# A change to a kernel

A Trainium2 kernel in raw Bass. Each change is traced through the code before it is run; then its result is given, and at the end why.

## The inputs

From the reference program:

~~~python
kernel_name = 'mk_gnn_ffn_d4_gnn_r16_832aa2'
~~~

The reference program's inputs, by name, type and shape:

~~~text
x: float32 [3125, 256]
src: int32 [50000]
dst: int32 [50000]
edge_type_16: int32 [50000]
edge_weight1: float32 [50000, 1]
L0_gnn_W1_l: float32 [256, 256]
L0_gnn_b1: float32 [256]
L0_gnn_W1_r: float32 [256, 256]
L0_gnn_W2_l: float32 [256, 256]
L0_gnn_b2: float32 [256]
L0_gnn_W2_r: float32 [256, 256]
L0_ffn_gamma: float32 [256]
L0_ffn_beta: float32 [256]
L0_ffn_Wr: float32 [256, 8]
L0_ffn_br: float32 [8]
L0_ffn_W1: float32 [8, 256, 512]
L0_ffn_b1: float32 [8, 512]
L0_ffn_W2: float32 [8, 512, 256]
L0_ffn_b2: float32 [8, 256]
L1_gnn_weight: float32 [8, 256, 256]
L1_gnn_w_comp: float32 [16, 8]
L1_gnn_h_bias: float32 [256]
L1_gnn_loop_weight: float32 [256, 256]
L1_ffn_gate_w: float32 [256, 8]
L1_ffn_gate_b: float32 [8]
L1_ffn_w1: float32 [8, 256, 1024]
L1_ffn_b1: float32 [8, 1024]
L1_ffn_w2: float32 [8, 1024, 256]
L1_ffn_b2: float32 [8, 256]
L2_gnn_W: float32 [256, 256]
L2_gnn_att: float32 [4, 128]
L2_ffn_Wg: float32 [256, 8]
L2_ffn_bg: float32 [8]
L2_ffn_W1: float32 [8, 256, 512]
L2_ffn_b1: float32 [8, 512]
L2_ffn_W2: float32 [8, 512, 256]
L2_ffn_b2: float32 [8, 256]
L3_gnn_W1: float32 [256, 256]
L3_gnn_al1: float32 [4, 64]
L3_gnn_ar1: float32 [4, 64]
L3_gnn_b1: float32 [256]
L3_gnn_W2: float32 [256, 256]
L3_gnn_al2: float32 [4, 64]
L3_gnn_ar2: float32 [4, 64]
L3_gnn_b2: float32 [256]
L3_ffn_sW1: float32 [256, 256]
L3_ffn_sb1: float32 [256]
L3_ffn_sW2: float32 [256, 128]
L3_ffn_sb2: float32 [128]
L3_ffn_sW3: float32 [128, 256]
L3_ffn_sb3: float32 [256]
L3_ffn_eW1: float32 [4, 256, 128]
L3_ffn_eb1: float32 [4, 128]
L3_ffn_eW2: float32 [4, 128, 64]
L3_ffn_eb2: float32 [4, 64]
L3_ffn_eW3: float32 [4, 64, 256]
L3_ffn_eb3: float32 [4, 256]
L3_ffn_gW: float32 [256, 4]
L3_ffn_gb: float32 [4]
~~~

## The kernel

This version passes the check below. Parts that the changes do not touch are left out, as marked.

~~~python
from contextlib import ExitStack
import concourse.bass as bass
from concourse import mybir
F32 = mybir.dt.float32
BF16 = mybir.dt.bfloat16
I32 = mybir.dt.int32
ALU = mybir.AluOpType
ACT = mybir.ActivationFunctionType
AX = mybir.AxisListType.X
P = 128
N = 3125
NT = -(-N // P)
NP = NT * P
TAIL = N - (NT - 1) * P
D = 256
KD = D // P
E = 50000
EP, EC = 125, 400
GS = 256
GC = GS // P
NG = (E - NT) // GS + NT
R = 16
NB = 8
HEADS = 4
HC = D // HEADS
TW = D + HEADS
U = 5
NI = NT // U
RING = 4
EPS = 1e-5
FAR = -1.0e30
FLT_MAX = 3.4028234663852886e38
assert EP * EC == E and NT % U == 0 and NG % RING == 0
class Stage:
    def __init__(self, nc, name):
        self.nc, self.name, self.sems, self.ctx = nc, name, [], ExitStack()
    def sb(self, name, shape, dt=F32):
        return self.ctx.enter_context(self.nc.sbuf_tensor(f"{self.name}_{name}", shape, dt))
    def ps(self, name, shape, dt=F32):
        return self.ctx.enter_context(self.nc.psum_tensor(f"{self.name}_{name}", shape, dt))
    def sem(self, name):
        self.sems.append(self.nc.alloc_semaphore(f"{self.name}_{name}"))
        return self.sems[-1]
    def block(self):
        return self.blocks.enter_context(self.nc.Block())
    def __enter__(self):
        self.blocks = ExitStack()
        return self
    def __exit__(self, *failed):
        self.blocks.close()
        self.nc.clear_and_free_semaphores(self.sems)
        self.nc.all_engine_barrier()
        self.ctx.close()
class Own:
    def __init__(self, eng, sem):
        self.eng, self.sem, self.total, self.base, self.n = eng, sem, 0, 0, 0
    def loop(self, i, per):
        self.total += self.n
        self.n, self.base, self.per = 0, self.total + i * per, per
    def end(self, count):
        assert self.n == self.per, (self.n, self.per)
        self.total += count * self.per
        self.base, self.n = self.total, 0
    def step(self, ins):
        ins.then_inc(self.sem, 1)
        self.n += 1
        self.eng.wait_ge(self.sem, self.base + self.n)
# ... lines 68 to 72 left out
    m.slots = nc.dram_tensor("slots", (NG * GS, 4), I32).ap()
# ... lines 74 to 87 left out
        hot = st.sb("hot", [EP, EC, NT])
# ... lines 89 to 106 left out
        block = st.block()
# ... lines 108 to 196 left out
        block = st.block()
# ... lines 198 to 214 left out
def norm(nc, m, name, source, table=None, scale_shift=None):
# ... lines 216 to 223 left out
        block = st.block()
# ... lines 225 to 266 left out
def over_tiles(nc, m, name, sources, weights, width, bias, epilogue, prologue=None, per=(1, 1), XT=None,
               transposed=(), store=None, scalar_step=None, extra=None):
    S = len(sources)
    K = S * KD
    with Stage(nc, name) as st:
        rows = st.sb("rows", [P, U, S * D])
# ... lines 273 to 275 left out
        turned = st.ps("turned", [P, 2, 512])
        total = st.ps("total", [P, 2, 512])
        own, loaded, rows_in, turned_in, cols_in, total_in, taken = (
            st.sem(n) for n in ("own", "loaded", "rows_in", "turned_in", "cols_in", "total_in", "taken"))
# ... lines 280 to 283 left out
        st.post, st.posted, st.stored = post, posted, stored
        block = st.block()
# ... lines 286 to 350 left out
        def _(pe):
# ... lines 352 to 357 left out
            def product(t, s):
# ... lines 359 to 379 left out
def flat(buf, t):
    return buf[:, bass.ds(t, 1), :].rearrange("p a d -> p (a d)")
# ... lines 382 to 385 left out
def over_edges(nc, m, name, table, column, weighted=False):
    width = D if weighted else TW
    with Stage(nc, name) as st:
        slot = st.sb("slot", [P, RING, GC, 4], I32)
        got = st.sb("got", [P, RING, GC, TW])
        hot = st.sb("hot", [P, RING, GC, P])
        agg = st.ps("agg", [P, RING, 512])
        slot_in = [st.sem(f"slot_in{s}") for s in range(RING)]
        rows_in = [st.sem(f"rows_in{s}") for s in range(RING)]
        own, hot_in, summed, added, turn, cleared = (st.sem(n) for n in ("own", "hot_in", "summed", "added", "turn", "cleared"))
        block = st.block()
        @block.sync
        def _(sp):
            slots = m.slots.rearrange("(c p) w -> p c w", p=P)
# ... lines 400 to 404 left out
        def _(gp):
            gp.wait_ge(cleared, 1)
            with gp.Fori(0, NG // RING) as i:
                for s in range(RING):
                    gp.wait_ge(slot_in[s], i * 16 + 16)
                    gp.sem_inc(turn)
                    for k in range(GC):
                        gp.indirect_dma_start(out=got[:, s, k, 0:D], out_offset=None, in_=table,
                                              in_offset=bass.IndirectOffsetOnAxis(ap=slot[:, s, k, column:column + 1], axis=0)
                                              ).then_inc(rows_in[s], 16)
        @block.vector
        def _(v):
# ... lines 417 to 421 left out
            with v.Fori(0, NG // RING) as i:
                window = []
# ... lines 424 to 475 left out
def gates(nc, m, name, experts, kind):
    with Stage(nc, name) as st:
        shape = [P, NT, experts]
        iota = st.sb("iota", [P, experts])
# ... lines 480 to 482 left out
        own, counted, asked, raised = (st.sem(n) for n in ("own", "counted", "asked", "raised"))
        block = st.block()
# ... lines 485 to 490 left out
        def _(v):
            me = Own(v, own)
            def spread(ap):
                return ap.unsqueeze(2).broadcast_to(shape)
            def exp():
                v.sem_inc(asked)
                asks[0] += 1
                v.wait_ge(raised, asks[0])
# ... lines 499 to 537 left out
def add_biases(nc, m, name, biases, gated=None):
    count = sum(b.shape[0] for b in biases)
    with Stage(nc, name) as st:
        b = st.sb("b", [count, D])
        gate = st.sb("gate", [P, U, count])
        turned = st.ps("turned", [P, U, P])
        total = st.ps("total", [P, U, 512])
        cold = st.sb("cold", [count, U, P])
        own, loaded, gate_in, turned_in, cold_in, total_in = (
            st.sem(n) for n in ("own", "loaded", "gate_in", "turned_in", "cold_in", "total_in"))
        block = st.block()
        @block.sync
        def _(sp):
            at = 0
# ... lines 552 to 580 left out
def bias_columns(nc, m, name, vectors, out):
    count = sum(x.shape[0] * x.shape[1] // P for x in vectors)
    with Stage(nc, name) as st:
        rows = st.sb("rows", [count, P])
        turned = st.ps("turned", [P, count])
        loaded, turned_in, copied = st.sem("loaded"), st.sem("turned_in"), st.sem("copied")
        block = st.block()
        @block.sync
        def _(sp):
            at = 0
# ... lines 591 to 603 left out
def experts_over_all(nc, m, name, w1, w2):
    count, _, H = w1.shape
    MB = H // P
    WIDE = U * P
    HALF = WIDE // 2
# ... lines 609 to 611 left out
    with Stage(nc, name) as st:
# ... lines 613 to 621 left out
        block = st.block()
# ... lines 623 to 631 left out
        def _(pe):
            def first(i, n):
# ... lines 634 to 636 left out
                for q in range(MB * 2):
                    mb, half = divmod(q, 2)
                    c = (i * UNITS + n) * MB * 2 + q
                    at = sp * WIDE + half * HALF
# ... lines 641 to 662 left out
        def _(a):
            a.sem_inc(act_in, HB)
            a.sem_inc(out_in, 2 * U)
            with a.Fori(0, count // RINGE) as i:
                for n in range(UNITS):
# ... lines 668 to 672 left out
                    for q in range(MB * 2):
                        mb, half = divmod(q, 2)
                        a.wait_ge(hid_in, (i * UNITS + n) * MB * 2 + q + 1)
                        nc.scalar.activation(act[:, n % 2, mb, half * HALF:(half + 1) * HALF], hid[:, q % HB, 0:HALF], ACT.Gelu,
                                             bias=b1s[:, n // NI, mb:mb + 1]).then_inc(act_in, 1)
# ... lines 678 to 693 left out
def relations(nc, m, name, bases, comp, table):
    PAIRS = R // 2
    BANKS = 4
    with Stage(nc, name) as st:
# ... lines 698 to 700 left out
        rows = st.sb("rows", [P, U, D])
        cols = st.sb("cols", [P, U, KD, P])
        outs = st.sb("outs", [P, U, R, D])
        turned = st.ps("turned", [P, 2, 512])
        total = st.ps("total", [P, BANKS, 512])
        own, loaded, mixed, rows_in, turned_in, cols_in, total_in, by_act, by_dve = (
            st.sem(n) for n in ("own", "loaded", "mixed", "rows_in", "turned_in", "cols_in", "total_in", "by_act", "by_dve"))
        outs_free, stored = st.sem("outs_free"), [st.sem(f"stored{s}") for s in range(U)]
        block = st.block()
# ... lines 710 to 750 left out
        def _(a):
            with a.Fori(0, NI) as i:
# ... lines 753 to 756 left out
                for s in range(U):
# ... lines 758 to 761 left out
                    for j in range(0, PAIRS, 2):
                        a.wait_ge(total_in, t * PAIRS + j + 1)
                        nc.scalar.copy(outs[:, s, 2 * j:2 * j + 2, :].rearrange("p r d -> p (r d)"), total[:, j % BANKS, :]).then_inc(by_act, 1)
        @block.tensor
        def _(pe):
            pe.wait_ge(mixed, 1)
            def turn(t, s):
                pe.wait_ge(rows_in, t + 1)
# ... lines 770 to 773 left out
                ins.then_inc(turned_in, 1)
            def product(t, s):
# ... lines 776 to 796 left out
        me.step(v.scalar_tensor_tensor(out=flat(m.X, t), in0=tmp[:, s, :], scalar=0.0, in1=flat(m.X, t), op0=ALU.max, op1=ALU.add))
    return epilogue
def take_places(nc, m, name, capacity, room):
    EX = 8
    with Stage(nc, name) as st:
        shape = [P, NT, EX]
        hot, ahead, excl = (st.sb(n, shape) for n in ("hot", "ahead", "excl"))
        zeros = st.sb("zeros", [P, NT])
        iota_e, node = st.sb("iota_e", [P, EX]), st.sb("node", [P, NT])
        pos, expert, kept, lost, rowf, spare = (st.sb(n, [P, NT]) for n in ("pos", "expert", "kept", "lost", "rowf", "spare"))
        sums = st.ps("sums", [P, 2, 512])
        own, counted, asked, summed = (st.sem(n) for n in ("own", "counted", "asked", "summed"))
        block = st.block()
# ... lines 810 to 816 left out
        def _(pe):
            pe.wait_ge(asked, 1)
            nc.tensor.matmul(sums[:, 0, 0:NT * EX], m.earlier[:, :], hot[:, :, :].rearrange("p t e -> p (t e)"), start=True, stop=True)
            nc.tensor.matmul(sums[:, 1, 0:NT * EX], m.ones[:, :], hot[:, :, :].rearrange("p t e -> p (t e)"), start=True, stop=True).then_inc(summed, 1)
# ... lines 821 to 853 left out
def clear_rows(nc, name, table, count):
    with Stage(nc, name) as st:
        per = count // P
        zeros = st.sb("zeros", [P, per * D])
        made, out = st.sem("made"), st.sem("out")
        block = st.block()
# ... lines 860 to 863 left out
        def _(sp):
            sp.wait_ge(made, 1)
            sp.dma_start(table[0:count, :].rearrange("(p t) d -> p (t d)", p=P), zeros[:, :]).then_inc(out, 16)
            sp.wait_ge(out, 16)
def experts_with_room(nc, m, name, taken_rows, made_rows, w1, w2, b2, room):
    count, _, H = w1.shape
    MB = H // P
    RT = room // P
    B = 2
    HB, YB = 3, 2
    with Stage(nc, name) as st:
        rows = st.sb("rows", [P, B, RT, D])
# ... lines 876 to 882 left out
        turned = st.ps("turned", [P, KD, 512])
        hid = st.ps("hid", [P, HB, 512])
        out = st.ps("out", [P, YB, 512])
        w_in = [st.sem(f"w_in{u}") for u in range(B)]
        stored = [st.sem(f"stored{u}") for u in range(B)]
        own, outs_free, done, turned_in, cols_in, hid_in, act_in, out_in, out_taken = (
            st.sem(n) for n in ("own", "outs_free", "done", "turned_in", "cols_in", "hid_in", "act_in", "out_in", "out_taken"))
        block = st.block()
        @block.sync
        def _(sp):
            def load(e, u):
                sp.wait_ge(done, e + 1)
                sp.dma_start(rows[:, u, :, :], taken_rows[bass.ds(e * room, room), :].rearrange("(t p) d -> p t d", p=P)).then_inc(w_in[u], 16)
                sp.dma_start(w1s[:, u, :, :], w1[bass.ds(e, 1)].rearrange("a (k p) h -> p (a k) h", p=P)).then_inc(w_in[u], 16)
                sp.dma_start(w2s[:, u, :, :], w2[bass.ds(e, 1)].rearrange("a (k p) d -> p (a k) d", p=P)).then_inc(w_in[u], 16)
                sp.dma_start(b2s[:, u, :], b2[bass.ds(e, 1), :]).then_inc(w_in[u], 16)
# ... lines 899 to 902 left out
        def _(gp):
            with gp.Fori(0, count // B) as i:
                for u in range(B):
                    e = i * B + u
                    gp.wait_ge(out_taken, YB + e * RT + RT)
                    gp.dma_start(made_rows[bass.ds(e * room, room), :].rearrange("(t p) d -> p t d", p=P), outs[:, u, :, :]).then_inc(stored[u], 16)
# ... lines 909 to 911 left out
        def _(pe):
            with pe.Fori(0, count // B) as i:
                for u in range(B):
# ... lines 915 to 919 left out
                    ins.then_inc(turned_in, 1)
# ... lines 921 to 935 left out
        def _(a):
            a.sem_inc(act_in, HB - 1)
            with a.Fori(0, count // B) as i:
                for u in range(B):
                    e = i * B + u
                    nc.scalar.copy(b1s[:, u, :], m.B1[:, bass.ds(e * MB, MB)]).then_inc(own, 1)
                    a.wait_ge(own, e + 1)
                    a.wait_ge(turned_in, e + 1)
                    nc.scalar.copy(cols[:, u, :, :].rearrange("p k n -> p (k n)"), turned[:, :, 0:room].rearrange("p k n -> p (k n)")).then_inc(cols_in, 1)
                    for mb in range(MB):
                        a.wait_ge(hid_in, e * MB + mb + 1)
                        nc.scalar.activation(act[:, u, mb, :], hid[:, mb % HB, 0:room], ACT.Relu, bias=b1s[:, u, mb:mb + 1]).then_inc(act_in, 1)
        @block.vector
        def _(v):
            v.sem_inc(out_taken, YB)
            v.sem_inc(done, B)
            v.sem_inc(outs_free, B)
            with v.Fori(0, count // B) as i:
                for u in range(B):
                    v.wait_ge(outs_free, i * B + u + 1)
                    for j in range(RT):
                        v.wait_ge(out_in, (i * B + u) * RT + j + 1)
                        v.tensor_copy(outs[:, u, j, :], out[:, j % YB, 0:D]).then_inc(out_taken, 1)
                    v.sem_inc(done)
def gather_back(nc, m, name, rows):
    LIMIT = 10000.0
    with Stage(nc, name) as st:
        idx = st.sb("idx", [P, U], I32)
        got = st.sb("got", [P, U, D])
        val, mask, low = st.sb("val", [P, U, D]), st.sb("mask", [P, U, D]), st.sb("low", [P, U, D])
        own, staged, got_in, turn = (st.sem(n) for n in ("own", "staged", "got_in", "turn"))
        block = st.block()
        @block.gpsimd
        def _(gp):
            with gp.Fori(0, NI) as i:
                gp.wait_ge(staged, i + 1)
                gp.sem_inc(turn)
                for s in range(U):
                    gp.indirect_dma_start(out=got[:, s, :], out_offset=None, in_=rows,
                                          in_offset=bass.IndirectOffsetOnAxis(ap=idx[:, s:s + 1], axis=0)).then_inc(got_in, 16)
        @block.vector
        def _(v):
            me = Own(v, own)
            with v.Fori(0, NI) as i:
                v.tensor_copy(idx[:, :], m.GET[:, bass.ds(i * U, U)]).then_inc(staged, 1)
# ... lines 981 to 988 left out
                me.step(v.tensor_tensor(mask[:, :, :], got[:, :, :], mask[:, :, :], ALU.subtract))
                me.step(v.tensor_tensor(got[:, :, :], mask[:, :, :], mask[:, :, :], ALU.mult))
                me.step(v.tensor_scalar(got[:, :, :], got[:, :, :], -1.0, 1.0, ALU.mult, ALU.add))
                me.step(v.tensor_tensor(low[:, :, :], low[:, :, :], got[:, :, :], ALU.mult))
                me.step(v.scalar_tensor_tensor(out=low[:, :, :], in0=mask[:, :, :], scalar=LIMIT, in1=low[:, :, :], op0=ALU.mult, op1=ALU.add))
                x = m.X[:, bass.ds(i * U, U), :]
                me.step(v.tensor_tensor(x, x, low[:, :, :], ALU.add))
            me.end(NI)
class Spread:
    def __init__(self, st, vectors):
        self.vectors = vectors
        self.tile = st.sb("spread", [P, len(vectors), D])
        self.loaded = st.sem("spread_in")
    def load(self, dma):
        for k, vector in enumerate(self.vectors):
            out = self.tile[:, k, :]
            if len(vector.shape) == 2:
                out = out.rearrange("p (h c) -> p h c", h=HEADS)
            dma.dma_start(out, vector.partition_broadcast(P)).then_inc(self.loaded, 16)
    def wait(self, eng):
        eng.wait_ge(self.loaded, 16 * len(self.vectors))
def heads(buf, t):
    return buf[:, bass.ds(t, 1), :].rearrange("p a (h c) -> p (a h) c", h=HEADS)
def attention_terms(nc, m, name, weight, transposed, to_source, to_destination):
    kept = {}
    def extra(st):
        kept["spread"] = Spread(st, [to_source, to_destination])
        kept["product"] = st.sb("product", [P, HEADS, HC])
        return kept["spread"]
    def prologue(v, me):
        kept["spread"].wait(v)
        me.step(v.memset(m.STATE[:, :, :], FAR))
    def epilogue(v, me, t, s, total):
        here = bass.ds(t, 1)
        rows = heads(m.AGG, t)
        product = kept["product"][:, :, :]
        spread = kept["spread"].tile
        me.step(v.tensor_copy(rows[:, :, 0:HC], total.rearrange("p (h c) -> p h c", h=HEADS)))
# ... lines 1027 to 1204 stand in the diff
        weight, inverse = st.sb("weight", [P, NT, HEADS]), st.sb("inverse", [P, NT, HEADS])
        empty = st.sb("empty", [P, NT, HEADS])
        value = st.sb("value", [P, NT, D])
        low = st.sb("low", [P, 2, U, D])
        own, low_in, exp_in = st.sem("own"), st.sem("low_in"), st.sem("exp_in")
        block = st.block()
        @block.sync
        def _(sp):
            if spread:
                spread.load(sp)
        @block.vector
        def _(v):
            me = Own(v, own)
            sums_of_weights = m.AGG[:, :, :].rearrange("p t (h c) -> p t h c", h=HEADS)[:, :, :, HC]
            if bias is None:
                me.step(v.tensor_scalar(weight[:, :, :], sums_of_weights, 1e-16, None, ALU.add))
            else:
                me.step(v.tensor_scalar(empty[:, :, :], sums_of_weights, 0.0, None, ALU.is_le))
                me.step(v.tensor_tensor(weight[:, :, :], sums_of_weights, empty[:, :, :], ALU.add))
                spread.wait(v)
            me.step(v.reciprocal(inverse[:, :, :], weight[:, :, :]))
            def before(g):
                part = slice(g * U, (g + 1) * U)
                here = value[:, part, :]
                for t in range(g * U, (g + 1) * U):
                    ins = v.tensor_tensor(value[:, t, :].rearrange("p (h c) -> p h c", h=HEADS),
                                          m.AGG[:, t, :].rearrange("p (h c) -> p h c", h=HEADS)[:, :, 0:HC],
                                          inverse[:, t, :].unsqueeze(2).broadcast_to([P, HEADS, HC]), ALU.mult)
                me.step(ins)
                if residual is not None:
                    me.step(v.tensor_tensor(here, here, residual[:, part, :], ALU.add))
                if bias is not None:
                    me.step(v.tensor_tensor(here, here, spread.tile[:, 0:1, :].broadcast_to([P, U, D]), ALU.add))
                v.tensor_scalar(low[:, g % 2, :, :], here, 0.0, None, ALU.min).then_inc(low_in, 1)
            def after(g):
                part = slice(g * U, (g + 1) * U)
                here = value[:, part, :]
                v.wait_ge(exp_in, g + 1)
                me.step(v.scalar_tensor_tensor(out=here, in0=here, scalar=0.0, in1=low[:, g % 2, :, :], op0=ALU.max, op1=ALU.add))
                if add_to:
                    me.step(v.scalar_tensor_tensor(out=out[:, part, :], in0=here, scalar=-1.0, in1=out[:, part, :], op0=ALU.add, op1=ALU.add))
                else:
                    me.step(v.tensor_scalar(out[:, part, :], here, -1.0, None, ALU.add))
            for g in range(NI):
                before(g)
                if g:
                    after(g - 1)
            after(NI - 1)
        @block.scalar
        def _(a):
            for g in range(NI):
                a.wait_ge(low_in, g + 1)
                nc.scalar.activation(low[:, g % 2, :, :], low[:, g % 2, :, :], ACT.Exp).then_inc(exp_in, 1)
def store_rows(nc, name, rows, table):
    with Stage(nc, name) as st:
        out = st.sem("out")
        block = st.block()
        @block.sync
        def _(sp):
            sp.dma_start(table.rearrange("(t p) d -> p t d", p=P), rows[:, :, :]).then_inc(out, 16)
            sp.wait_ge(out, 16)
# ... lines 1266 to 1272 stand in the diff
        attention_out(nc, m, name + "_out", out, add_to, bias=bias, residual=residual)
def small_networks(nc, m, name, nets):
    WIDE = U * P
    HALF = WIDE // 2
    HB, YB = 4, 3
    with Stage(nc, name) as st:
        loaded = st.sem("loaded")
        tiles = []
        for j, (w1, w2, w3, _, _) in enumerate(nets):
            h1, h2 = w1.shape[1], w2.shape[1]
            tiles.append((st.sb(f"w1_{j}", [P, KD, h1]), st.sb(f"w2_{j}", [P, h1 // P, h2]), st.sb(f"w3_{j}", [h2, D]), h1 // P, h2))
        act1 = st.sb("act1", [P, 2, 2, WIDE])
        act2 = st.sb("act2", [P, 2, WIDE])
        hid = st.ps("hid", [P, HB, 512])
        out = st.ps("out", [P, YB, 512])
        hid_in, act_in, out_in, out_taken = (st.sem(n) for n in ("hid_in", "act_in", "out_in", "out_taken"))
        J = len(nets)
        units = [(j, layer, mb, half) for j in range(J) for layer in (1, 2)
                 for mb in range(tiles[j][3] if layer == 1 else 1) for half in range(2)]
        UN = len(units)
        ends = {(j, layer): max(n for n, u in enumerate(units) if u[:2] == (j, layer)) + 1 for j in range(J) for layer in (1, 2)}
        block = st.block()
# ... lines 1295 to 1301 left out
        def _(pe):
            pe.wait_ge(loaded, 48 * J)
            def hidden(i, n):
# ... lines 1305 to 1308 left out
                if layer == 1:
                    for k in range(KD):
                        ins = nc.tensor.matmul(bank, t1[:, k, mb * P:(mb + 1) * P], m.XT[:, k, bass.ds(i * WIDE + half * HALF, HALF)],
# ... lines 1312 to 1333 left out
        def _(a):
            a.sem_inc(act_in, HB - 2)
            a.sem_inc(out_in, 2 * U)
            with a.Fori(0, NI) as i:
                for n, (j, layer, mb, half) in enumerate(units):
                    h2 = tiles[j][4]
                    a.wait_ge(hid_in, i * UN + n + 1)
                    if layer == 1:
                        nc.scalar.activation(act1[:, j % 2, mb, half * HALF:(half + 1) * HALF], hid[:, n % HB, 0:HALF], ACT.Relu,
                                             bias=m.B1[:, nets[j][3] + mb:nets[j][3] + mb + 1]).then_inc(act_in, 1)
                    else:
                        a.wait_ge(out_in, 2 * U + (i * J + j - 1) * U if not (j == 0) else (i * J + 1) * U)
                        nc.scalar.activation(act2[0:h2, j % 2, half * HALF:(half + 1) * HALF], hid[0:h2, n % HB, 0:HALF], ACT.Relu,
                                             bias=m.B1[0:h2, nets[j][4]:nets[j][4] + 1]).then_inc(act_in, 1)
        @block.vector
        def _(v):
            v.sem_inc(out_taken, YB)
            with v.Fori(0, NI) as i:
                for j in range(J):
                    for s in range(U):
# ... lines 1354 to 1357 left out
                        v.scalar_tensor_tensor(out=x, in0=out[:, (j * U + s) % YB, 0:D], scalar=m.GATE[:, bass.ds(t, 1), j:j + 1].rearrange("p a d -> p (a d)"),
                                               in1=x, op0=ALU.mult, op1=ALU.add).then_inc(out_taken, 1)
def whole_gate(nc, m, name, column):
    with Stage(nc, name) as st:
        block = st.block()
# ... lines 1363 to 1365 left out
def narrow_columns(nc, m, name, vectors, out, at):
    count, width = vectors.shape
    with Stage(nc, name) as st:
        rows = st.sb("rows", [count, width])
        turned = st.ps("turned", [width, count])
        loaded, turned_in = st.sem("loaded"), st.sem("turned_in")
        block = st.block()
        @block.sync
        def _(sp):
            sp.dma_start(rows[:, :], vectors).then_inc(loaded, 16)
        @block.tensor
        def _(pe):
            pe.wait_ge(loaded, 16)
            nc.tensor.transpose(turned[:, :], rows[:, :], m.ident[0:count, 0:count]).then_inc(turned_in, 1)
        @block.vector
        def _(v):
            v.wait_ge(turned_in, 1)
            v.tensor_copy(out[0:width, at:at + count], turned[:, :])
class Memory:
    def __init__(self, nc, ctx):
        def sb(name, shape, dt=F32):
            return ctx.enter_context(nc.sbuf_tensor(name, shape, dt))
        self.X = sb("X", [P, NT, D])
        self.XN = sb("XN", [P, NT, D])
        self.window = sb("window", [1, NG], I32)
        self.ident = sb("ident", [P, P])
        self.earlier = sb("earlier", [P, P])
        self.ones = sb("ones", [P, P])
        self.iota = sb("iota", [P, P])
# ... lines 1395 to 1397 left out
    def buffer(self, ctx, name, shape, dt=F32):
        self.uses += 1
        return ctx.enter_context(self.nc.sbuf_tensor(f"{name}_{self.uses}", shape, dt))
# ... lines 1401 to 1417 left out
def capacity_layer(nc, m, name, a):
# ... lines 1419 to 1421 left out
    taken = nc.dram_tensor("taken_rows", (EX * room + NP, D), F32).ap()
# ... lines 1423 to 1463 left out
def program(nc, a, out):
    with ExitStack() as ctx:
        m = Memory(nc, ctx)
        rows = nc.dram_tensor("rows_table", (NP, D), F32).ap()
# ... lines 1468 to 1497 left out
        for k, (out_, add_to, residual) in enumerate(((m.XN, False, None), (m.X, True, m.XN))):
            n = str(k + 1)
            attention_layer(nc, m, "gat" + n, wide, a["L3_gnn_W" + n], False, a["L3_gnn_al" + n], a["L3_gnn_ar" + n],
                            out_, add_to, bias=a["L3_gnn_b" + n], residual=residual)
        small_layer(nc, m, "ffn3", a)
        with Stage(nc, "end") as st:
            stored = st.sem("stored")
# ... lines 1505 to 1524 left out
~~~

## The check

Each version is built for the chip and then run in the instruction-level simulator with its race detector on. The run must end, and the outputs must be finite and agree with the reference within bounds. A version can fail by a data race, a semaphore race, a deadlock, NaN or inf, wrong values, a read of memory that it has not written, or a refusal by the build. The simulator fills memory that was never written with NaN and refuses most reads of bytes that still belong to an earlier tile.

## Change 1, to the kernel above

~~~diff
--- before.py
+++ after.py
@@ -1027,178 +1027,224 @@
         me.step(v.tensor_tensor(product, rows[:, :, 0:HC], spread[:, 0, :].rearrange("p (h c) -> p h c", h=HEADS), ALU.mult))
         me.step(v.tensor_reduce(rows[:, :, HC], product, AX, ALU.add))
         me.step(v.tensor_tensor(product, rows[:, :, 0:HC], spread[:, 1, :].rearrange("p (h c) -> p h c", h=HEADS), ALU.mult))
-        me.step(v.tensor_reduce(m.STATE[:, here, HEADS:2 * HEADS].rearrange("p a d -> p (a d)"), product, AX, ALU.add))
+        me.step(v.tensor_reduce(m.STATE[:, here, 0:HEADS].rearrange("p a d -> p (a d)"), product, AX, ALU.add))
     over_tiles(nc, m, name, [from_xn(m)], [weight], D, None, epilogue, prologue=prologue, per=(1, 5),
                transposed=(0,) if transposed else (), extra=extra)
 def attention_over_edges(nc, m, name, table):
-    STATE = 3 * HEADS
     HW = HC + 1
-    with Stage(nc, name) as st:
-        slot = st.sb("slot", [P, RING, GC, 4], I32)
-        got = st.sb("got", [P, RING, GC, TW])
-        hot = st.sb("hot", [P, RING, GC, P])
-        cold = st.sb("cold", [P, RING, GC, P])
-        away = st.sb("away", [P, RING, GC * P])
-        spare = st.sb("spare", [P, HEADS, GC * P])
-        now = st.sb("now", [P, RING, STATE])
-        shift = st.sb("shift", [P, RING, HEADS])
-        raised = st.sb("raised", [P, RING, HEADS])
-        drop = st.sb("drop", [P, RING, HEADS])
-        factor = st.sb("factor", [P, RING, HEADS])
-        score = st.sb("score", [P, RING, GC, HEADS])
-        score2 = st.sb("score2", [P, RING, GC, HEADS])
+    B, Q = 5, 4
+    G, C = B * Q, B * GC
+    with Stage(nc, name) as st:
+        slot = st.sb("slot", [P, Q, C, 4], I32)
+        got = st.sb("got", [P, Q, C, TW])
+        hot = st.sb("hot", [P, Q, C, P])
+        cold = st.sb("cold", [P, 2, C, P])
+        away = st.sb("away", [P, 2, B, GC * P])
+        spare = st.sb("spare", [P, 2, HEADS, GC * P])
+        most = st.sb("most", [P, 2, B, HEADS])
+        now = st.sb("now", [P, 2, B, 2 * HEADS])
+        before = st.sb("before", [P, 2, B, HEADS])
+        drop = st.sb("drop", [P, 2, B, HEADS])
+        factor = st.sb("factor", [P, 2, B, HEADS])
+        score = st.sb("score", [P, 2, C, HEADS])
+        score2 = st.sb("score2", [P, 2, C, HEADS])
         far = st.sb("far", [P, 1])
         turned = st.ps("turned", [P, 512])
         lines = st.ps("lines", [P, 2, HEADS, GC * P])
         found_bank = st.ps("found", [P, 512])
-        found = found_bank[:, 0:RING * GC * 2 * HEADS].rearrange("p (s k j) -> p s k j", s=RING, k=GC)
+        found = found_bank[:, 0:C * 2 * HEADS].rearrange("p (k j) -> p k j", k=C)
         agg = st.ps("agg", [P, 2, 512])
-        slot_in = [st.sem(f"slot_in{s}") for s in range(RING)]
-        rows_in = [st.sem(f"rows_in{s}") for s in range(RING)]
+        slot_in = [st.sem(f"slot_in{q}") for q in range(Q)]
+        rows_in = [st.sem(f"rows_in{q}") for q in range(Q)]
         own, hot_in, summed, added, turn, cleared, turned_in, away_in = (
             st.sem(n) for n in ("own", "hot_in", "summed", "added", "turn", "cleared", "turned_in", "away_in"))
-        lines_in, raised_in, factor_in, found_in, scored, exps, scaled = (
-            st.sem(n) for n in ("lines_in", "raised_in", "factor_in", "found_in", "scored", "exps", "scaled"))
-        block = st.block()
+        lines_in, maxed, raised_in, factor_in, found_in, scored, exps, scaled = (
+            st.sem(n) for n in ("lines_in", "maxed", "raised_in", "factor_in", "found_in", "scored", "exps", "scaled"))
+        block = st.block()
+        def terms(q):
+            return got[:, q, :, :].rearrange("p k (h c) -> p k h c", h=HEADS)[:, :, :, HC]
         @block.sync
         def _(sp):
             slots = m.slots.rearrange("(c p) w -> p c w", p=P)
-            with sp.Fori(0, NG // RING) as i:
-                for s in range(RING):
-                    sp.wait_ge(added, i * RING + s + 1)
-                    sp.dma_start(slot[:, s, :, :], slots[:, bass.ds((i * RING + s) * GC, GC), :]).then_inc(slot_in[s], 16)
+            with sp.Fori(0, NG // G) as i:
+                for q in range(Q):
+                    sp.wait_ge(added, i * G + (q + 1) * B)
+                    sp.dma_start(slot[:, q, :, :], slots[:, bass.ds((i * Q + q) * C, C), :]).then_inc(slot_in[q], 16)
         @block.gpsimd
         def _(gp):
-            with gp.Fori(0, NG // RING) as i:
-                for s in range(RING):
-                    gp.wait_ge(slot_in[s], i * 16 + 16)
+            with gp.Fori(0, NG // G) as i:
+                for q in range(Q):
+                    gp.wait_ge(slot_in[q], i * 16 + 16)
                     gp.sem_inc(turn)
-                    for k in range(GC):
-                        gp.indirect_dma_start(out=got[:, s, k, :], out_offset=None, in_=table,
-                                              in_offset=bass.IndirectOffsetOnAxis(ap=slot[:, s, k, 0:1], axis=0)
-                                              ).then_inc(rows_in[s], 16)
+                    for k in range(C):
+                        gp.indirect_dma_start(out=got[:, q, k, :], out_offset=None, in_=table,
+                                              in_offset=bass.IndirectOffsetOnAxis(ap=slot[:, q, k, 0:1], axis=0)
+                                              ).then_inc(rows_in[q], 16)
         @block.vector
         def _(v):
             me = Own(v, own)
             me.step(v.memset(m.AGG[:, :, :], 0.0))
             me.step(v.memset(far[:, :], FAR))
             v.sem_inc(cleared)
-            v.sem_inc(added, RING)
-            with v.Fori(0, NG // RING) as i:
-                me.loop(i, RING * 11)
-                window = []
-                for s in range(RING):
-                    v.wait_ge(slot_in[s], i * 16 + 16)
-                    for k in range(GC):
-                        ins = v.tensor_scalar(hot[:, s, k, :], m.iota[:, :], slot[:, s, k, 2:3].bitcast(F32), None, ALU.is_equal)
-                    ins.then_inc(hot_in, 1)
-                    window.append(v.value_load(m.window[0:1, bass.ds(i * RING + s, 1)], min_val=0, max_val=NT - 1))
-                def raise_shift(s):
-                    g = i * RING + s
-                    cur = now[:, s, :]
-                    state = flat(m.STATE, window[s])
-                    me.step(v.tensor_copy(cur, state))
+            v.sem_inc(added, G)
+            v.sem_inc(maxed, 2)
+            with v.Fori(0, NG // G) as i:
+                me.loop(i, Q * (B + 8))
+                windows = {}
+                def make_hot(q):
+                    v.wait_ge(slot_in[q], i * 16 + 16)
+                    places = slot[:, q, :, 2:3].bitcast(F32)
+                    v.tensor_tensor(hot[:, q, :, :], m.iota[:, :].unsqueeze(1).broadcast_to([P, C, P]),
+                                    places.broadcast_to([P, C, P]), ALU.is_equal).then_inc(hot_in, 1)
+                    windows[q] = [v.value_load(m.window[0:1, bass.ds(i * G + q * B + s, 1)], min_val=0, max_val=NT - 1) for s in range(B)]
+                def largest(q, s):
+                    g = i * G + q * B + s
+                    w = (q * B + s) % 2
                     v.wait_ge(lines_in, g + 1)
                     v.wait_ge(away_in, g + 1)
+                    v.wait_ge(maxed, g + 1)
                     v.sem_inc(turn)
                     for h in range(HEADS):
-                        ins = v.tensor_tensor_reduce(out=spare[:, h, :], in0=away[:, s, :], in1=lines[:, s % 2, h, :], scale=1.0,
-                                                     scalar=cur[:, h:h + 1], op0=ALU.add, op1=ALU.max, accum_out=raised[:, s, h:h + 1])
+                        ins = v.tensor_tensor_reduce(out=spare[:, w, h, :], in0=away[:, q % 2, s, :], in1=lines[:, w, h, :], scale=1.0,
+                                                     scalar=FAR, op0=ALU.add, op1=ALU.max, accum_out=most[:, q % 2, s, h:h + 1])
+                    ins.then_inc(maxed, 1)
+                def raise_shifts(q):
+                    v.wait_ge(maxed, i * G + (q + 1) * B + 2)
+                    u = q % 2
+                    for s in range(B):
+                        ins = v.tensor_tensor(most[:, u, s, :], most[:, u, s, :], flat(m.STATE, windows[q][s])[:, 0:HEADS], ALU.add)
                     me.step(ins)
-                    me.step(v.tensor_tensor(shift[:, s, :], raised[:, s, :], cur[:, HEADS:2 * HEADS], ALU.add))
-                    me.step(v.scalar_tensor_tensor(out=shift[:, s, :], in0=shift[:, s, :], scalar=0.2, in1=shift[:, s, :], op0=ALU.mult, op1=ALU.max))
-                    v.tensor_copy(cur[:, 0:HEADS], raised[:, s, :])
-                    me.step(v.tensor_tensor(drop[:, s, :], cur[:, 2 * HEADS:STATE], shift[:, s, :], ALU.subtract))
-                    me.step(v.tensor_copy(cur[:, 2 * HEADS:STATE], shift[:, s, :]))
+                    me.step(v.scalar_tensor_tensor(out=most[:, u, :, :], in0=most[:, u, :, :], scalar=0.2, in1=most[:, u, :, :], op0=ALU.mult, op1=ALU.max))
+                    for s in range(B):
+                        state = flat(m.STATE, windows[q][s])
+                        v.tensor_scalar(before[:, u, s, :], state[:, HEADS:2 * HEADS], 1.0, None, ALU.mult)
+                        me.step(v.tensor_tensor(state[:, HEADS:2 * HEADS], state[:, HEADS:2 * HEADS], most[:, u, s, :], ALU.max))
+                        ins = v.tensor_scalar(now[:, u, s, :], state, 1.0, None, ALU.mult)
+                    me.step(ins)
                     v.sem_inc(raised_in)
-                    me.step(v.tensor_copy(state, cur))
-                def scores(s):
-                    g = i * RING + s
-                    v.wait_ge(found_in, g + 1)
-                    z = found[:, s, :, :]
-                    terms = got[:, s, :, :].rearrange("p k (h c) -> p k h c", h=HEADS)[:, :, :, HC]
-                    me.step(v.tensor_tensor(score[:, s, :, :], terms, z[:, :, 0:HEADS], ALU.add))
-                    me.step(v.scalar_tensor_tensor(out=score2[:, s, :, :], in0=score[:, s, :, :], scalar=0.2,
-                                                   in1=score[:, s, :, :], op0=ALU.mult, op1=ALU.max))
-                    me.step(v.tensor_tensor(score[:, s, :, :], score2[:, s, :, :], z[:, :, HEADS:2 * HEADS], ALU.subtract))
-                    me.step(v.tensor_scalar(score2[:, s, :, :], score[:, s, :, :], 0.0, None, ALU.min))
+                    me.step(v.tensor_tensor(drop[:, u, :, :], before[:, u, :, :], now[:, u, :, HEADS:2 * HEADS], ALU.subtract))
+                    v.sem_inc(raised_in)
+                def scores(q):
+                    v.wait_ge(found_in, i * Q + q + 1)
+                    u = q % 2
+                    me.step(v.tensor_tensor(score[:, u, :, :], terms(q), found[:, :, 0:HEADS], ALU.add))
+                    me.step(v.scalar_tensor_tensor(out=score2[:, u, :, :], in0=score[:, u, :, :], scalar=0.2,
+                                                   in1=score[:, u, :, :], op0=ALU.mult, op1=ALU.max))
+                    me.step(v.tensor_tensor(score[:, u, :, :], score2[:, u, :, :], found[:, :, HEADS:2 * HEADS], ALU.subtract))
+                    me.step(v.tensor_scalar(score2[:, u, :, :], score[:, u, :, :], 0.0, None, ALU.min))
                     v.sem_inc(scored)
-                def scale(s):
-                    v.wait_ge(exps, i * RING + s + 1)
-                    rows = got[:, s, :, :].rearrange("p k (h c) -> p (k h) c", h=HEADS)
-                    v.tensor_tensor(rows[:, :, 0:HC], rows[:, :, 0:HC], rows[:, :, HC:HW].broadcast_to([P, GC * HEADS, HC]), ALU.mult).then_inc(scaled, 1)
-                def add(s):
-                    g = i * RING + s
+                def scale(q):
+                    v.wait_ge(exps, i * Q + q + 1)
+                    for s in range(B):
+                        rows = got[:, q, s * GC:(s + 1) * GC, :].rearrange("p k (h c) -> p (k h) c", h=HEADS)
+                        v.tensor_tensor(rows[:, :, 0:HC], rows[:, :, 0:HC], rows[:, :, HC:HW].broadcast_to([P, GC * HEADS, HC]), ALU.mult).then_inc(scaled, 1)
+                def add(q, s):
+                    g = i * G + q * B + s
+                    if s == 0:
+                        v.wait_ge(factor_in, i * Q + q + 1)
                     v.wait_ge(summed, g + 1)
-                    v.wait_ge(factor_in, g + 1)
-                    rows = heads(m.AGG, window[s])
+                    v.wait_ge(added, g + G)
+                    rows = heads(m.AGG, windows[q][s])
                     for h in range(HEADS):
-                        ins = v.scalar_tensor_tensor(out=rows[:, h, :], in0=rows[:, h, :], scalar=factor[:, s, h:h + 1],
-                                                     in1=agg[:, s % 2, h * HW:(h + 1) * HW], op0=ALU.mult, op1=ALU.add)
+                        ins = v.scalar_tensor_tensor(out=rows[:, h, :], in0=rows[:, h, :], scalar=factor[:, q % 2, s, h:h + 1],
+                                                     in1=agg[:, (q * B + s) % 2, h * HW:(h + 1) * HW], op0=ALU.mult, op1=ALU.add)
                     ins.then_inc(added, 1)
-                    v.wait_ge(added, RING + g + 1)
-                for step, s in ((raise_shift, 0), (raise_shift, 1), (scores, 0), (raise_shift, 2), (scale, 0), (scores, 1), (add, 0),
-                                (raise_shift, 3), (scale, 1), (scores, 2), (add, 1), (scale, 2), (scores, 3), (add, 2), (scale, 3), (add, 3)):
-                    step(s)
-            me.end(NG // RING)
+                make_hot(0)
+                for q in range(Q):
+                    largest(q, 0)
+                    largest(q, 1)
+                    if q:
+                        add(q - 1, 0)
+                    if q + 1 < Q:
+                        make_hot(q + 1)
+                    for s in range(2, B):
+                        largest(q, s)
+                        if q and s + 1 < B:
+                            add(q - 1, s - 1)
+                    raise_shifts(q)
+                    if q:
+                        add(q - 1, B - 2)
+                    scores(q)
+                    if q:
+                        add(q - 1, B - 1)
+                    scale(q)
+                for s in range(B):
+                    add(Q - 1, s)
+            me.end(NG // G)
         @block.scalar
         def _(a):
             a.wait_ge(cleared, 1)
-            with a.Fori(0, NG // RING) as i:
-                def factors(s):
-                    a.wait_ge(raised_in, i * RING + s + 1)
-                    nc.scalar.activation(factor[:, s, :], drop[:, s, :], ACT.Exp).then_inc(factor_in, 1)
-                def exp(s):
-                    a.wait_ge(scored, i * RING + s + 1)
-                    terms = got[:, s, :, :].rearrange("p k (h c) -> p k h c", h=HEADS)[:, :, :, HC]
-                    nc.scalar.activation(terms, score2[:, s, :, :], ACT.Exp).then_inc(exps, 1)
-                for s in range(RING):
-                    a.wait_ge(turned_in, i * RING + s + 1)
-                    nc.scalar.copy(cold[:, s, :, :].rearrange("p k n -> p (k n)"), turned[:, 0:GC * P])
-                    nc.scalar.activation(away[:, s, :], turned[:, 0:GC * P], ACT.Identity, bias=far[:, 0:1], scale=-FAR).then_inc(away_in, 1)
-                for step, s in ((factors, 0), (factors, 1), (exp, 0), (factors, 2), (exp, 1), (factors, 3), (exp, 2), (exp, 3)):
-                    step(s)
+            with a.Fori(0, NG // G) as i:
+                def turn_in(q):
+                    for s in range(B):
+                        a.wait_ge(turned_in, i * G + q * B + s + 1)
+                        nc.scalar.copy(cold[:, q % 2, s * GC:(s + 1) * GC, :].rearrange("p k n -> p (k n)"), turned[:, 0:GC * P])
+                        nc.scalar.activation(away[:, q % 2, s, :], turned[:, 0:GC * P], ACT.Identity, bias=far[:, 0:1], scale=-FAR).then_inc(away_in, 1)
+                turn_in(0)
+                for q in range(Q):
+                    if q + 1 < Q:
+                        turn_in(q + 1)
+                    a.wait_ge(raised_in, 2 * (i * Q + q) + 2)
+                    nc.scalar.activation(factor[:, q % 2, :, :], drop[:, q % 2, :, :], ACT.Exp).then_inc(factor_in, 1)
+                    a.wait_ge(scored, i * Q + q + 1)
+                    nc.scalar.activation(terms(q), score2[:, q % 2, :, :], ACT.Exp).then_inc(exps, 1)
         @block.tensor
         def _(pe):
-            with pe.Fori(0, NG // RING) as i:
-                def turn_hot(s):
-                    g = i * RING + s
-                    pe.wait_ge(hot_in, g + 1)
-                    if s:
+            with pe.Fori(0, NG // G) as i:
+                def turn_hot(q, s):
+                    g = i * G + q * B + s
+                    if s == 0:
+                        pe.wait_ge(hot_in, i * Q + q + 1)
+                    if q or s:
                         pe.wait_ge(away_in, g)
                     for k in range(GC):
-                        ins = nc.tensor.transpose(turned[:, k * P:(k + 1) * P], hot[:, s, k, :], m.ident[:, :])
+                        ins = nc.tensor.transpose(turned[:, k * P:(k + 1) * P], hot[:, q, s * GC + k, :], m.ident[:, :])
                     ins.then_inc(turned_in, 1)
-                def spread(s):
-                    g = i * RING + s
-                    pe.wait_ge(rows_in[s], i * 16 * GC + 16 * GC)
-                    if s >= 2:
-                        pe.wait_ge(raised_in, g - 1)
+                def spread(q, s):
+                    g = i * G + q * B + s
+                    if s == 0:
+                        pe.wait_ge(rows_in[q], i * 16 * C + 16 * C)
+                    pe.wait_ge(maxed, g + 1)
                     for h in range(HEADS):
                         for k in range(GC):
                             at = h * HW + HC
-                            ins = nc.tensor.transpose(lines[:, s % 2, h, k * P:(k + 1) * P],
-                                                      got[:, s, k, at:at + 1].broadcast_to([P, P]), m.ident[:, :])
+                            ins = nc.tensor.transpose(lines[:, (q * B + s) % 2, h, k * P:(k + 1) * P],
+                                                      got[:, q, s * GC + k, at:at + 1].broadcast_to([P, P]), m.ident[:, :])
                     ins.then_inc(lines_in, 1)
-                def find(s):
-                    g = i * RING + s
-                    pe.wait_ge(raised_in, g + 1)
-                    pe.wait_ge(away_in, g + 1)
-                    if s:
-                        pe.wait_ge(scored, g)
+                def find(q):
+                    pe.wait_ge(raised_in, 2 * (i * Q + q) + 1)
+                    pe.wait_ge(away_in, i * G + (q + 1) * B)
+                    for k in range(C):
+                        ins = nc.tensor.matmul(found[:, k, :], cold[:, q % 2, k, :], now[:, q % 2, k // GC, :], start=True, stop=True)
+                    ins.then_inc(found_in, 1)
+                def total(q, s):
+                    g = i * G + q * B + s
+                    pe.wait_ge(scaled, g + 1)
+                    pe.wait_ge(added, g + G - 1)
                     for k in range(GC):
-                        ins = nc.tensor.matmul(found[:, s, k, :], cold[:, s, k, :], now[:, s, HEADS:STATE], start=True, stop=True)
-                    ins.then_inc(found_in, 1)
-                def total(s):
-                    g = i * RING + s
-                    pe.wait_ge(scaled, g + 1)
-                    pe.wait_ge(added, RING - 1 + g if s >= 2 else RING + i * RING)
-                    for k in range(GC):
-                        ins = nc.tensor.matmul(agg[:, s % 2, 0:TW], hot[:, s, k, :], got[:, s, k, :], start=(k == 0), stop=(k == GC - 1))
+                        ins = nc.tensor.matmul(agg[:, (q * B + s) % 2, 0:TW], hot[:, q, s * GC + k, :], got[:, q, s * GC + k, :],
+                                               start=(k == 0), stop=(k == GC - 1))
                     ins.then_inc(summed, 1)
-                for step, s in ((turn_hot, 0), (turn_hot, 1), (turn_hot, 2), (turn_hot, 3), (spread, 0), (spread, 1), (find, 0),
-                                (spread, 2), (find, 1), (total, 0), (spread, 3), (find, 2), (total, 1), (find, 3), (total, 2), (total, 3)):
-                    step(s)
+                for s in range(B):
+                    turn_hot(0, s)
+                for q in range(Q):
+                    spread(q, 0)
+                    spread(q, 1)
+                    if q:
+                        total(q - 1, 0)
+                        total(q - 1, 1)
+                    for s in range(2, B):
+                        if q + 1 < Q:
+                            turn_hot(q + 1, s - 2)
+                        spread(q, s)
+                        if q:
+                            total(q - 1, s)
+                    if q + 1 < Q:
+                        turn_hot(q + 1, B - 2)
+                        turn_hot(q + 1, B - 1)
+                    find(q)
+                for s in range(B):
+                    total(Q - 1, s)
 def attention_out(nc, m, name, out, add_to, bias=None, residual=None):
     with Stage(nc, name) as st:
         spread = Spread(st, [bias]) if bias is not None else None
@@ -1266,7 +1312,7 @@
 def attention_layer(nc, m, name, wide, weight, transposed, to_source, to_destination, out, add_to, bias=None, residual=None):
     with ExitStack() as held:
         m.AGG = m.buffer(held, "AGG", [P, NT, TW])
-        m.STATE = m.buffer(held, "STATE", [P, NT, 3 * HEADS])
+        m.STATE = m.buffer(held, "STATE", [P, NT, 2 * HEADS])
         attention_terms(nc, m, name + "_terms", weight, transposed, to_source, to_destination)
         store_rows(nc, name + "_table", m.AGG, wide)
         attention_over_edges(nc, m, name + "_edges", wide)
~~~

### Trace

1. Hunks in order.
- `attention_terms`: the destination term goes to `STATE[..., 0:HEADS]`.
- Buffers: `B, Q = 5, 4`, `G = 20`, `C = 10`; `slot`, `got`, `hot` get Q slots of C chunks; `cold`, `away`, `now`, `drop`, `factor`, `score`, `score2`, `spare` get two slots; new `most`, `before`; `found` loses its ring; new semaphore `maxed`.
- Sync and GpSimd: one slot DMA and C gathers per batch.
- VectorE: `make_hot`, `largest`, `raise_shifts`, `scores`, `scale`, `add`, new order.
- ScalarE: `turn_in` one batch ahead, one `factor` and one `exp` per batch.
- TensorE: new waits and order.
- `attention_layer`: `STATE` shrinks to `2 * HEADS` columns.

2. Counts. NG = 49975 // 256 + 25 = 220, so 11 trips. Steps per batch: 1 + 1 + B + 1 + 1 in `raise_shifts`, 4 in `scores`, total 13 = B + 8. The assert holds. PSUM: `turned` 1 bank, `lines` 2 × 4 KiB = 4, `found` 1 (80 columns), `agg` 2; total 8.

3. SBUF per partition: `got` 41600, `hot` 20480, `cold` 10240, `away` 10240, `spare` 8192, `slot` 640, small tiles about 1600: about 93 KB. X, XN, AGG add 77200, constants about 4 KB: about 174 KB. Lines 1395 to 1397 and outer buffers are left out, so the total cannot be closed; the visible part fits.

4. Slot reuse. `sp.wait_ge(added, i * G + (q + 1) * B)`, with `added` preset to 20: trip 0 needs 5 to 20, met at once. Trip 1, q = 0 needs 25, the five adds of batch 0 of trip 0; q = 3 needs 40. Those adds follow `summed`, `scaled`, `exps` and `rows_in`, so earlier gathers and readers of `got[q]`, `hot[q]` are complete. Trip 10, q = 3 needs 220 of a final 240. `rows_in[q]` counts 160 per trip and the wait is for the full count. Closed.

5. `lines` and `maxed` (preset 2). `spread` of group g waits `maxed >= g + 1`: `largest(g - 2)` complete, the last reader of slot g % 2 (G is even). `largest` waits the same value before rewriting `spare[w]`. `raise_shifts` waits `i * G + (q + 1) * B + 2`: 7 for batch 0, all five `largest`. The increment sits on the fourth reduce; the Trainium skill (PSUM — Partial Sum Buffer) calls the VectorE and ScalarE queues strict FIFO, with engine-attached updates firing on completion.

6. `turned`. `turn_hot` waits `away_in >= g`, except q = s = 0. There the previous trip's `find(3)` waited `away_in >= i * G + 20`, which covers it.

7. `cold` and `away` rewrite. `turn_in(q + 1)` writes slot (q + 1) % 2, last read by `find(q - 1)` and `largest(q - 1, ·)`. On TensorE `turn_hot(q + 1, 0)` follows `find(q - 1)`, which waited `raised_in`, itself after the `maxed` wait. `turned_in` fires on a later matmul than `find(q - 1)`; the Trainium skill (TensorE: Matmul & The Clock Gate) states that matmuls end in program order. ScalarE also waited `scored` for batch q − 1, which follows `found_in`. For `turn_in(2)` that is batch 0's `scored`. Closed twice.

8. `found`, now without the `scored` wait. Can `find(q)` write while `scores(q - 1)` reads? `find(q)` waits `raised_in >= 2 * (i * Q + q) + 1`, raised by VectorE after the stepped `scores(q - 1)`. TensorE also waited `scaled` in `total(q - 1, ·)`. No collision. Ten single-matmul groups in one bank use disjoint columns and accumulate nothing.

9. `agg`. `total` waits `added >= g + 19`: add g − 2 complete for g ≥ 2 needs 20 + (g − 1), which matches. `add` waits `added >= g + 20`, the previous add complete, which orders two adds on one window. The `added` waits of sync and TensorE in trip 0 can be met by the preset alone, one increment; later values come in VectorE order.

10. `factor`, `drop`, `now`, `score2`. `factor[q % 2]` is rewritten after the second `raised_in` of batch q; `add(q - 2, 4)` came earlier, and `add(q - 1, 0)` waited for it. `drop[u]` rewrite follows `add(q - 2, 0)`'s `factor_in` wait. `now[u]` follows `found_in` of q − 2. `score2[u]` follows `exps` of q − 2. `most[u]` rewrite follows the stepped `raise_shifts(q - 2)`. All closed.

11. Inside `raise_shifts`. `before` read of `state[:, HEADS:2 * HEADS]` carries no step, and the next instruction writes those columns: a write after read on one engine. The `now` copy for s is unstepped too, and the max of s + 1 overwrites the same columns when two groups share a window. Each reader is issued ahead of the writer in a FIFO queue; the measured same-engine hazard is read after write. Reads after writes are covered: `now` follows `me.step(... ALU.max)`, `before` of s + 1 follows the same step, `drop` follows `me.step(ins)`. Whether the detector demands a wait for same-engine write after read, the Trainium skill does not say. This remains a possible B.

12. Deadlock, batch 1. TensorE: spread(1,0), spread(1,1), total(0,0), total(0,1), turn_hot(2,0), spread(1,2), total(0,2). VectorE: largest(1,0), largest(1,1), add(0,0), make_hot(2), largest(1,2), add(0,1), largest(1,3), add(0,2), largest(1,4), add(0,3). The condition `s + 1 < B` fails at s = 4, so that last add is not issued there: add(0,3) comes after `raise_shifts(1)`, add(0,4) after `scores(1)`. total(0,2) needs add(0,0); total(0,3) needs add(0,1); total(0,4) needs add(0,2): all issued before `raise_shifts`. `find(1)` needs only `raised_in` and `away_in >= 10`. ScalarE finishes `turn_in(2)` before `factor(1)`; its transposes precede `find(1)`, and it starts after `exp(0)`. spread(1,0) needs largest(0,3). add(0,0) needs `factor(0)`, issued before `exp(0)`. Tail: total(3,s) needs add(3,s−2) and total(3,0) needs add(2,3). No cycle.

13. Values. `STATE` starts at `FAR`; columns 0:4 hold the destination term, 4:8 the running shift. `most` = leaky(max + destination); leaky is monotone, so the max of shifts equals the old shift. `factor` = exp(before − now) per group in order; `now` = [destination, shift] matches `found`. A node without edges: `most` ≈ −1e30, leaky gives −2e29, which exceeds FAR; drop ≈ −8e29, factor 0 on zero rows. The first real group gives exp(−2e29 − x) = 0. Padded edges give finite scores clamped at 0, multiplied by zero `hot`. Finite throughout.

14. Legality. `make_hot` uses `tensor_tensor` on two broadcast SBUF operands from partition 0. Each reduce has one PSUM input; `scalar=FAR` is an fp32 immediate. `windows` holds twenty loaded values per trip, up to about fifteen live; the register budget is not stated, the Trainium skill does not say, so a refusal is possible but not shown.

15. Weighing. No certain fault was found. Possible ones: register shortage at build, then the unstepped reads of step 11. The riskiest new cross-engine access is the unringed `found`, closed by `pe.wait_ge(raised_in, 2 * (i * Q + q) + 1)`. The forecast is a pass, with moderate confidence.

Verdict before the run: it passes the check (chance of passing: 62 in 100).

### Result

The version failed with a data race.

~~~text
RaceCondition: Single-core race (core 0)
WRITE(STATE_18) without proper synchronization with prior op READ(STATE_18) which is DVE instruction #3949, but this WRITE is only synchronized with DVE instructions through #3948.
Prior Instruction I-9181 : DVE TensorScalarPtr wait:S[gat0_edges_own]>=R[DVE_tmp_9178] out=[dt.float32@gat0_edges_now_set:[[80, 128], [1, 8]]] in=[dt.float32@STATE_18_set:R[DVE_tmp_9131][[200, 128], [1, 8]], 1] op0=AluOpType.mult reverse0=False op1=AluOpType.bypass reverse1=False apply_transpose=False is_tensor_scalar_addr=False is_scalar_tensor_tensor=False is_tensor_tensor_scan=False negate_second_output=False 
Current Instruction I-9189 : DVE TensorTensor out=[dt.float32@STATE_18_set:R[DVE_tmp_9187][[200, 128], [1, 4]]] in=[dt.float32@STATE_18_set:R[DVE_tmp_9187][[200, 128], [1, 4]], dt.float32@gat0_edges_most_set+4:[[40, 128], [1, 4]]] op=AluOpType.max  update:S[gat0_edges_own]++1
~~~

## Trying a fix

Step 11 found this: I-9181 (#3949) is the unstepped `now` copy for s = 0, reading all eight `STATE` columns; I-9189 is the s = 1 `ALU.max` write, covered only through #3948. The unstepped `before` read is the same slip, so both copies need steps.

~~~diff
--- before.py
+++ after.py
@@ -1090,5 +1090,5 @@
             v.sem_inc(maxed, 2)
             with v.Fori(0, NG // G) as i:
-                me.loop(i, Q * (B + 8))
+                me.loop(i, Q * (3 * B + 7))
                 windows = {}
                 def make_hot(q):
@@ -1118,8 +1118,7 @@
                     for s in range(B):
                         state = flat(m.STATE, windows[q][s])
-                        v.tensor_scalar(before[:, u, s, :], state[:, HEADS:2 * HEADS], 1.0, None, ALU.mult)
+                        me.step(v.tensor_scalar(before[:, u, s, :], state[:, HEADS:2 * HEADS], 1.0, None, ALU.mult))
                         me.step(v.tensor_tensor(state[:, HEADS:2 * HEADS], state[:, HEADS:2 * HEADS], most[:, u, s, :], ALU.max))
-                        ins = v.tensor_scalar(now[:, u, s, :], state, 1.0, None, ALU.mult)
-                    me.step(ins)
+                        me.step(v.tensor_scalar(now[:, u, s, :], state, 1.0, None, ALU.mult))
                     v.sem_inc(raised_in)
                     me.step(v.tensor_tensor(drop[:, u, :, :], before[:, u, :, :], now[:, u, :, HEADS:2 * HEADS], ALU.subtract))
~~~

Every `STATE` read in the shift loop now completes before the next write, whichever windows coincide. A batch takes 1 + 1 + 3B + 1 steps in `raise_shifts` and 4 in `scores`, so 3B + 7 = 22, which `me.loop` now states. The added waits concern VectorE alone and add no cycle. Remaining risk is a later fault hidden by this stop, in `added`, `agg` or the values; the recount of those found none. Chance of passing: 82 in 100.

The patched version passed the check.

The pass confirms that steps close the reported pair. "So both copies need steps" claims too much: either step alone orders that pair. "The unstepped `before` read is the same slip" is not shown either: the `before` read for s = 0 stood unstepped just ahead of the s = 0 `ALU.max` on the same columns, and the run went past that write and stopped only at the one for s = 1. The `before` step already covers the previous group's `now` copy, so at least four of the nine added waits are more than needed; the last `now` step is still required. Batching stays. The patched version was not run on a chip.

## Why change 1 failed

The race message decides the rule: for this pair, queue order did not count, and the write had to be synchronized with the earlier read even on one engine. Before the change, `me.step(v.tensor_copy(cur, state))` protected that read.

Harm on a chip is unsettled and not run. The Trainium skill (VectorE: DVE Perf Modes) measures stale same-engine reads after writes.

The trace in hindsight. Step 11 named the reported pair, then leaned on "Each reader is issued ahead of the writer in a FIFO queue" and left it as "a possible B". It left open whether the check wants a wait there, and step 15 forecast a pass all the same. It also never weighed how often groups share a window: 220 groups over 25 tiles is about nine each.

The original code steps reads ahead of overwrites. `me.step(v.tensor_tensor(drop[:, s, :], cur[:, 2 * HEADS:STATE], ...))` precedes the copy into those columns, and the reduce of `product` is stepped before `product` is rewritten. The new loop drops that habit.

Step 15 ranked "register shortage at build" first and called `found` the riskiest new cross-engine access. The patched version keeps the same `value_load` calls and the same `found` waits, so neither was a fault for the check. Steps 5 and 8 hold. Step 9 is wrong to say that TensorE's `added` waits in trip 0 can be met by the preset alone: the preset is 20, and `total(0, 2)` already waits for 21, that is for add(0,0), as step 12 says. Step 12 corrected its own misplaced add(0,3).

To carry over. When a change batches VectorE steps so that only the last instruction of a loop is waited on, list each unstepped read against the next write of the same bytes, including addresses held in registers that can coincide. This check reported such a same-engine write after read as a race.
